# A change to a kernel

A Trainium2 kernel in Tile for eight cores. Each change is traced through the code before it is run; then its result is given, and at the end why.

## The reference

~~~python
import numpy as np
import jax
import jax.numpy as jnp
def _softmax(x, axis=-1):
    return jax.nn.softmax(x, axis=axis)
def _gelu(x):
    return jax.nn.gelu(x, approximate=True)
def _silu(x):
    return jax.nn.silu(x)
def _sigmoid(x):
    return jax.nn.sigmoid(x)
def _layernorm(x, axis=-1, eps=1e-05):
    m = jnp.mean(x, axis=axis, keepdims=True)
    v = jnp.var(x, axis=axis, keepdims=True)
    return (x - m) / jnp.sqrt(v + eps)
def _scatter_add(tgt, idx, src, axis=0):
    return tgt.at[idx].add(src)
def _segment_sum(src, seg, n):
    return jax.ops.segment_sum(src, seg, n)
kernel_name = 'mk_sandwich_d1_jaxref_r4_263028'
def setup_float32(seed: int=0):
    np.random.seed(seed)
    _w = jnp.asarray
    def _L0_attn_setup():
        import jax, jax.numpy as jnp
        import numpy as np
        B, S, DM = (2, 512, 512)
        H, KVH, HD = (16, 4, 128)
        REP = H // KVH
        ROPE_BASE = 10000.0
        EPS = 1e-06
        def _rope_tables(seq_len, dim):
            inv_freq = 1.0 / ROPE_BASE ** (jnp.arange(0, dim, 2, dtype=jnp.float32) / dim)
            t = jnp.arange(seq_len, dtype=jnp.float32)
            freqs = jnp.outer(t, inv_freq)
            emb = jnp.concatenate([freqs, freqs], -1)
            return (jnp.cos(emb), jnp.sin(emb))
        def _rotate_half(x):
            d = x.shape[-1] // 2
            return jnp.concatenate([-x[..., d:], x[..., :d]], axis=-1)
        key = jax.random.key(0)
        k0, k1, k2, k3, k4 = jax.random.split(key, 5)
        w = lambda k, o, i: jax.random.normal(k, (o, i), jnp.float32) * (1.0 / np.sqrt(i))
        return {'x': jax.random.normal(k0, (B, S, DM), jnp.float32), 'Wq': w(k1, H * HD, DM), 'Wk': w(k2, KVH * HD, DM), 'Wv': w(k3, KVH * HD, DM), 'Wo': w(k4, DM, H * HD)}
    _L0_attn_in = _L0_attn_setup()
    def _L0_ffn_setup():
        import jax, jax.numpy as jnp
        import numpy as np
        def _sparsify_2to4(h):
            B, S, I = h.shape
            g = h.reshape(B, S, I // 4, 4)
            a = jnp.abs(g)
            _, idx = jax.lax.top_k(a, 2)
            pos = jnp.arange(4)
            mask = (pos == idx[..., 0:1]) | (pos == idx[..., 1:2])
            return (g * mask.astype(g.dtype)).reshape(B, S, I)
        key = jax.random.key(0)
        k1, k2, k3, k4 = jax.random.split(key, 4)
        B, S, H, I = (4, 512, 512, 2048)
        x = jax.random.normal(k1, (B, S, H), dtype=jnp.float32)
        w_gate = jax.random.normal(k2, (H, I), dtype=jnp.float32) / np.sqrt(H)
        w_up = jax.random.normal(k3, (H, I), dtype=jnp.float32) / np.sqrt(H)
        w_down = jax.random.normal(k4, (I, H), dtype=jnp.float32) / np.sqrt(I)
        return {'x': x, 'w_gate': w_gate, 'w_up': w_up, 'w_down': w_down}
    _L0_ffn_in = _L0_ffn_setup()
    _d = {'L0_attn_x': _L0_attn_in['x'], 'L0_attn_Wq': _L0_attn_in['Wq'], 'L0_attn_Wk': _L0_attn_in['Wk'], 'L0_attn_Wv': _L0_attn_in['Wv'], 'L0_attn_Wo': _L0_attn_in['Wo'], 'L0_ffn_w_gate': _L0_ffn_in['w_gate'], 'L0_ffn_w_up': _L0_ffn_in['w_up'], 'L0_ffn_w_down': _L0_ffn_in['w_down']}
    _x0 = _d['L0_attn_x']
    _d['L0_attn_x'] = jax.random.normal(jax.random.fold_in(jax.random.key(0), 1), (2, 1024, 512), dtype=_x0.dtype)
    del _x0
    return _d
def reference_float32(L0_attn_x, L0_attn_Wq, L0_attn_Wk, L0_attn_Wv, L0_attn_Wo, L0_ffn_w_gate, L0_ffn_w_up, L0_ffn_w_down):
    def _L0_attn_ref(x, Wq, Wk, Wv, Wo):
        import jax, jax.numpy as jnp
        import numpy as np
        B, S, DM = (2, 512, 512)
        H, KVH, HD = (16, 4, 128)
        REP = H // KVH
        ROPE_BASE = 10000.0
        EPS = 1e-06
        def _rope_tables(seq_len, dim):
            inv_freq = 1.0 / ROPE_BASE ** (jnp.arange(0, dim, 2, dtype=jnp.float32) / dim)
            t = jnp.arange(seq_len, dtype=jnp.float32)
            freqs = jnp.outer(t, inv_freq)
            emb = jnp.concatenate([freqs, freqs], -1)
            return (jnp.cos(emb), jnp.sin(emb))
        def _rotate_half(x):
            d = x.shape[-1] // 2
            return jnp.concatenate([-x[..., d:], x[..., :d]], axis=-1)
        bsz, seq_len, _ = x.shape
        q = (x @ Wq.T).reshape(bsz, seq_len, H, HD).transpose(0, 2, 1, 3)
        k = (x @ Wk.T).reshape(bsz, seq_len, KVH, HD).transpose(0, 2, 1, 3)
        v = (x @ Wv.T).reshape(bsz, seq_len, KVH, HD).transpose(0, 2, 1, 3)
        cos, sin = _rope_tables(seq_len, HD)
        cos, sin = (cos[None, None], sin[None, None])
        q = q * cos + _rotate_half(q) * sin
        k = k * cos + _rotate_half(k) * sin
        k = jnp.repeat(k, REP, axis=1)
        v = jnp.repeat(v, REP, axis=1)
        qf = jax.nn.elu(q) + 1.0
        kf = jax.nn.elu(k) + 1.0
        qf_t = qf.transpose(2, 0, 1, 3)
        kf_t = kf.transpose(2, 0, 1, 3)
        v_t = v.transpose(2, 0, 1, 3)
        def step(carry, inp):
            state, z = carry
            q_s, k_s, v_s = inp
            state = state + k_s[..., :, None] * v_s[..., None, :]
            z = z + k_s
            num = jnp.einsum('bhe,bhed->bhd', q_s, state)
            den = jnp.einsum('bhe,bhe->bh', q_s, z)[..., None] + EPS
            return ((state, z), num / den)
        init = (jnp.zeros((bsz, H, HD, HD), x.dtype), jnp.zeros((bsz, H, HD), x.dtype))
        _, out = jax.lax.scan(step, init, (qf_t, kf_t, v_t))
        out = out.transpose(1, 0, 2, 3).reshape(bsz, seq_len, H * HD)
        return out @ Wo.T
    def _L0_ffn_ref(x, w_gate, w_up, w_down):
        import jax, jax.numpy as jnp
        import numpy as np
        def _sparsify_2to4(h):
            B, S, I = h.shape
            g = h.reshape(B, S, I // 4, 4)
            a = jnp.abs(g)
            _, idx = jax.lax.top_k(a, 2)
            pos = jnp.arange(4)
            mask = (pos == idx[..., 0:1]) | (pos == idx[..., 1:2])
            return (g * mask.astype(g.dtype)).reshape(B, S, I)
        h = jax.nn.silu(jnp.einsum('bsh,hi->bsi', x, w_gate)) * jnp.einsum('bsh,hi->bsi', x, w_up)
        h_sparse = _sparsify_2to4(h)
        return jnp.einsum('bsi,ih->bsh', h_sparse, w_down)
    x = L0_attn_x
    x = x + _layernorm(_L0_attn_ref(_layernorm(x, axis=-1), L0_attn_Wq, L0_attn_Wk, L0_attn_Wv, L0_attn_Wo), axis=-1)
    x = x + _layernorm(_L0_ffn_ref(_layernorm(x, axis=-1), L0_ffn_w_gate, L0_ffn_w_up, L0_ffn_w_down), axis=-1)
    return x
_drawn_inputs = setup_float32
def setup_float32(seed=0):
    import zlib
    import numpy as np
    out = dict(_drawn_inputs(seed))
    spreads = {}
    factors = {}
    for name, (base, spread) in spreads.items():
        noise = np.random.default_rng([zlib.crc32(name.encode()), seed]).standard_normal(out[name].shape)
        drawn = base * np.exp(spread * noise) if base else spread * noise
        out[name] = jnp.asarray(drawn.astype(out[name].dtype))
    for name, factor in factors.items():
        out[name] = (out[name] * factor).astype(out[name].dtype)
    return out
def setup_inputs():
    return {k: jnp.asarray(v).astype(jnp.bfloat16) for k, v in setup_float32(0).items()}
def reference(**inputs):
    out = reference_float32(**{k: v.astype(jnp.float32) for k, v in inputs.items()})
    return jax.tree.map(lambda v: v.astype(jnp.bfloat16), out)
~~~

## The kernel

This version passes the check below.

~~~python
import numpy as np
import ml_dtypes
import concourse.bass as bass
from concourse import mybir
from concourse.libnrt import (
    PhysicalAddress,
    get_dma_mask_from_physical,
    logical_to_physical_core_id,
)
BF = mybir.dt.bfloat16
F32 = mybir.dt.float32
U16 = mybir.dt.uint16
ALU = mybir.AluOpType
ACTF = mybir.ActivationFunctionType
POOL = mybir.EngineType.Pool
S = 1024
D = 512
NH = 4
HD = 128
NT = 4
HSCALE = 2.0**-40
def input_shard_spec():
    g = ("core_b", "hbm")
    return {
        "L0_attn_x": ("core_a", None, None),
        "L0_attn_Wq": (g, None),
        "L0_attn_Wk": (g, None),
        "L0_attn_Wv": (g, None),
        "L0_attn_Wo": (None, g),
    }
def _rope_tables():
    inv = 1.0 / 10000.0 ** (np.arange(0, HD, 2, dtype=np.float32) / HD)
    fr = np.outer(np.arange(S, dtype=np.float32), inv.astype(np.float32)).T
    cos, sin = np.cos(fr), np.sin(fr)
    c = np.concatenate([cos, cos], 0)
    s = np.concatenate([sin, -sin], 0)
    return c.astype(ml_dtypes.bfloat16), s.astype(ml_dtypes.bfloat16)
def _arm_rank(arm):
    return arm.logical % 8, arm.logical - arm.logical % 8
def _peer(arm, rank):
    _, base = _arm_rank(arm)
    phys = logical_to_physical_core_id(base + rank, arm.node_id_4, trn_type="TRN2")
    me = int(arm) % 128
    return PhysicalAddress.from_phys(phys, node_id=arm.node_id_4), get_dma_mask_from_physical(me, phys)
def kernel(tc, ins, outs):
    nc = tc.nc
    V, A, G, PE, SP = nc.vector, nc.scalar, nc.gpsimd, nc.tensor, nc.sync
    x, wq, wk, wv, wo = (ins["L0_attn_" + n] for n in ("x", "Wq", "Wk", "Wv", "Wo"))
    wg, wu, wd = (ins["L0_ffn_w_" + n] for n in ("gate", "up", "down"))
    out = outs[0]
    cos_np, sin_np = _rope_tables()
    cos_d = nc.inline_tensor(cos_np, name="rope_cos")
    sin_d = nc.inline_tensor(sin_np, name="rope_sin")
    idn_d = nc.inline_tensor(np.eye(128).astype(ml_dtypes.bfloat16), name="ident")
    pid = nc.sync.partition_id()
    j_own = pid % 4
    with (
        tc.tile_pool(name="const", bufs=1) as cp,
        tc.tile_pool(name="work", bufs=2) as wp,
        tc.tile_pool(name="work1", bufs=1) as w1,
        tc.tile_pool(name="small", bufs=4) as sp_,
        tc.tile_pool(name="psum", bufs=5, space=bass.MemoryType.PSUM) as pp,
        tc.tile_pool(name="psum_n", bufs=1, space=bass.MemoryType.PSUM) as ppn,
        tc.tile_pool(name="psum_s", bufs=1, space=bass.MemoryType.PSUM) as pps,
    ):
        def ps(shape, dt=F32):
            return pp.tile(shape, dt, name="ps", tag="ps")
        R = [cp.tile([128, 4, D], BF, name=f"recv{h}") for h in range(2)]
        O = [cp.tile([128, 8, D], BF, name=f"outall{h}") for h in range(2)]
        for h in range(2):
            G.memset(O[h][:], 0.0)
        xs = cp.tile([128, 8, D], BF, name="xs")
        xt = x[0, :, :].rearrange("(t p) d -> p t d", p=128)
        wk_sb = cp.tile([128, D], BF, name="wk_sb")
        wv_sb = cp.tile([128, D], BF, name="wv_sb")
        wq_sb = cp.tile([128, 4, D], BF, name="wq_sb")
        wo_sb = cp.tile([128, 4, 512], BF, name="wo_sb")
        idn = cp.tile([128, 128], BF, name="idn")
        cos = cp.tile([128, S], BF, name="cos")
        sin = cp.tile([128, S], BF, name="sin")
        SP.dma_start(out=xs[:, 0:2, :], in_=xt[:, 0:2, :])
        A.dma_start(out=idn[:], in_=idn_d[:, :])
        SP.dma_start(out=xs[:, 2:4, :], in_=xt[:, 2:4, :])
        A.dma_start(out=wk_sb[:], in_=wk[:, :])
        SP.dma_start(out=wq_sb[:], in_=wq[:, :].rearrange("(o p) d -> p o d", p=128))
        SP.dma_start(out=wv_sb[:], in_=wv[:, :])
        SP.dma_start(out=cos[:], in_=cos_d[:, :])
        SP.dma_start(out=sin[:], in_=sin_d[:, :])
        SP.dma_start(out=wo_sb[:], in_=wo[:, :].rearrange("(o p) d -> p o d", p=128))
        SP.dma_start(out=xs[:, 4:8, :], in_=xt[:, 4:8, :])
        xo = cp.tile([128, 2, D], BF, name="xo")
        for h in range(2):
            SP.dma_start(out=xo[:, h, :], in_=x[0, bass.ds(j_own * 128 + h * 512, 128), :])
        wg_sb = cp.tile([128, 4, 2048], BF, name="wg_sb")
        wu_sb = cp.tile([128, 4, 2048], BF, name="wu_sb")
        wd_sb = cp.tile([128, 4, 4, D], BF, name="wd_sb")
        SP.dma_start(out=wg_sb[:], in_=wg[:, :].rearrange("(k p) i -> p k i", p=128))
        SP.dma_start(out=wu_sb[:], in_=wu[:, :].rearrange("(k p) i -> p k i", p=128))
        SP.dma_start(out=wd_sb[:], in_=wd[:, :].rearrange("(b p j) d -> p b j d", p=128, j=4))
        mhalf = cp.tile([128, 1], F32, name="mhalf")
        V.memset(mhalf[:], -0.5)
        cc = tc.collective(
            replica_groups=[list(range(8))],
            shared_outs=[R[0][:], R[1][:], O[0][:], O[1][:]],
            sems=6,
        )
        with cc as cc:
            _body(tc, nc, locals(), ps, out)
def _body(tc, nc, L, ps, out):
    V, A, G, PE, SP = nc.vector, nc.scalar, nc.gpsimd, nc.tensor, nc.sync
    cp, wp, w1, sp_, pps, ppn, cc = L["cp"], L["wp"], L["w1"], L["sp_"], L["pps"], L["ppn"], L["cc"]
    xs, xo, R, O = L["xs"], L["xo"], L["R"], L["O"]
    idn, cos, sin = (L[n] for n in ("idn", "cos", "sin"))
    wg_sb, wu_sb, wd_sb = L["wg_sb"], L["wu_sb"], L["wd_sb"]
    def wtrans(name, blocks):
        n = len(blocks(0))
        dst = cp.tile([128, 4, n * 128], BF, name=name)
        if n == 1:
            p = ps([128, 4, 128], BF)
            for k in range(4):
                PE.transpose(p[:, k, :], blocks(k)[0], idn[:])
            A.copy(dst[:].rearrange("p k o -> p (k o)"), p[:].rearrange("p k o -> p (k o)"))
        else:
            for k in range(4):
                p = ps([128, n, 128], BF)
                for i, b in enumerate(blocks(k)):
                    PE.transpose(p[:, i, :], b, idn[:])
                A.copy(dst[:, k, :], p[:].rearrange("p k o -> p (k o)"))
        return dst
    xnT = [cp.tile([128, 4, 512], BF, name=f"xnT{h}") for h in range(2)]
    def stats(src):
        st = sp_.tile([128, 6], F32, name="st")
        V.bn_stats(st[:], src)
        mv = sp_.tile([128, 2], F32, name="mv")
        V.bn_aggr(mv[:], st[:])
        return mv
    def rstd(mv, eps=1e-5):
        r = sp_.tile([128, 1], F32, name="rstd")
        ve = sp_.tile([128, 1], F32, name="ve")
        V.tensor_scalar(ve[:], mv[:, 1:2], eps, None, op0=ALU.add)
        G.tensor_tensor(r[:], ve[:], L["mhalf"][:], op=ALU.pow)
        return r
    def norm_T(src, dst):
        mv = stats(src)
        r = rstd(mv)
        xn = wp.tile([128, D], BF, name="xn")
        V.tensor_scalar(xn[:], src, mv[:, 0:1], r[:], op0=ALU.subtract, op1=ALU.mult)
        p = ps([128, 4, 128], BF)
        for k in range(4):
            PE.transpose(p[:, k, :], xn[:, k * 128 : (k + 1) * 128], idn[:])
        A.copy(dst, p[:])
    def ln_half(h):
        for t in range(NT):
            norm_T(xs[:, h * NT + t, :], xnT[h][:, :, t * 128 : (t + 1) * 128])
    wkT = wtrans("wkT", lambda k: [L["wk_sb"][:, k * 128 : (k + 1) * 128]])
    ln_half(0)
    wqT = wtrans("wqT", lambda k: [L["wq_sb"][:, o, k * 128 : (k + 1) * 128] for o in range(4)])
    wvT = wtrans("wvT", lambda k: [L["wv_sb"][:, k * 128 : (k + 1) * 128]])
    woT = wtrans("woT", lambda k: [L["wo_sb"][:, o, k * 128 : (k + 1) * 128] for o in range(4)])
    S_ps = pps.tile([128, 129], F32, name="S_ps")
    S_sb = [cp.tile([128, 129], BF, name=f"S_sb{c}") for c in range(7)]
    def features(h, lhs, n, dst):
        q = wp.tile([128, n, 512], BF, name="q_raw", tag="q_raw")
        for i in range(n):
            p = ps([128, 512])
            for k in range(4):
                PE.matmul(p[:], lhsT=lhs(i, k), rhs=xnT[h][:, k, :], start=k == 0, stop=k == 3)
            A.copy(q[:, i, :], p[:])
        sl = slice(h * 512, (h + 1) * 512)
        bc = lambda t, lo, hi: t[lo:hi, sl].unsqueeze(1).to_broadcast([hi - lo, n, 512])
        a = wp.tile([128, n, 512], BF, name="ra", tag="ra")
        b = wp.tile([128, n, 512], BF, name="rb", tag="rb")
        V.tensor_tensor(a[:], q[:], bc(cos, 0, 128), op=ALU.mult)
        V.tensor_tensor(b[0:64], q[64:128], bc(sin, 64, 128), op=ALU.mult)
        V.tensor_tensor(b[64:128], q[0:64], bc(sin, 0, 64), op=ALU.mult)
        r = wp.tile([128, n, 512], BF, name="rr", tag="rr")
        V.tensor_tensor(r[:], a[:], b[:], op=ALU.add)
        e, rl = q, a
        A.activation(e[:], r[:], ACTF.Exp)
        A.activation(rl[:], r[:], ACTF.Relu)
        V.tensor_scalar(e[:], e[:], 1.0, None, op0=ALU.min)
        V.tensor_tensor(dst, e[:], rl[:], op=ALU.add)
    def attention_half(h):
        kT = cp.tile([128, 512], BF, name=f"kT{h}")
        features(h, lambda i, k: wkT[:, k, :], 1, kT[:].unsqueeze(1))
        p = ps([128, 4, 128])
        v = cp.tile([128, 4, 129], BF, name=f"v{h}")
        G.memset(v[:, :, 128:129], 1.0)
        for t in range(NT):
            for k in range(4):
                PE.matmul(p[:, t, :], lhsT=xnT[h][:, k, t * 128 : (t + 1) * 128], rhs=wvT[:, k, :], start=k == 0, stop=k == 3)
        A.copy(v[:, :, 0:128], p[:])
        kk = cp.tile([128, 4, 128], BF, name=f"kk{h}")
        p = ps([128, 4, 128], BF)
        for t in range(NT):
            PE.transpose(p[:, t, :], kT[:, t * 128 : (t + 1) * 128], idn[:])
        A.copy(kk[:], p[:])
        qf = cp.tile([128, NH, 512], BF, name=f"qf{h}")
        for hp in range(2):
            features(h, lambda i, k: wqT[:, k, (2 * hp + i) * 128 : (2 * hp + i + 1) * 128], 2, qf[:, 2 * hp : 2 * hp + 2, :])
        part = cp.tile([128, 4, D], BF, name=f"part{h}")
        for t in range(NT):
            c = h * NT + t
            ts_ = slice(t * 128, (t + 1) * 128)
            s_ps = ps([128, NH, 128])
            PE.matmul(s_ps[:], lhsT=kT[:, ts_], rhs=qf[:, :, ts_], start=True, stop=True)
            s_raw = wp.tile([128, NH, 128], BF, name="s_raw")
            A.copy(s_raw[:], s_ps[:])
            sc = wp.tile([128, NH, 128], BF, name="sc")
            G.affine_select(sc[:], s_raw[:], pattern=[[0, NH], [1, 128]], compare_op=ALU.is_ge, fill=0.0, base=0, channel_multiplier=-1)
            nd = ppn.tile([128, 2, 512], F32, name="nd")
            for i in range(NH):
                o = nd[:, i // 2, (i % 2) * 129 : (i % 2 + 1) * 129]
                if c > 0:
                    PE.matmul(o, lhsT=qf[:, i, ts_], rhs=S_sb[c - 1][:], start=True, stop=False)
                PE.matmul(o, lhsT=sc[:, i, :], rhs=v[:, t, :], start=c == 0, stop=True)
            nd4 = nd[:, :, 0:258].rearrange("p a (b e) -> p a b e", e=129)
            rd = sp_.tile([128, 2, 2, 1], F32, name="rd")
            V.tensor_scalar(rd[:], nd4[:, :, :, 128:129], 1e-6, None, op0=ALU.add)
            V.reciprocal(rd[:], rd[:])
            on = wp.tile([128, 2, 2, 128], BF, name="on")
            V.tensor_tensor(on[:], nd4[:, :, :, 0:128], rd[:].to_broadcast([128, 2, 2, 128]), op=ALU.mult)
            if c < 7:
                PE.matmul(S_ps[:], lhsT=kk[:, t, :], rhs=v[:, t, :], start=c == 0, stop=c == 6, skip_group_check=True)
                V.tensor_copy(S_sb[c][:], S_ps[:])
            o_ps = ps([128, NH, 128], BF)
            for i in range(NH):
                PE.transpose(o_ps[:, i, :], on[:, i // 2, i % 2, :], idn[:])
            oT = wp.tile([128, NH, 128], BF, name="oT")
            A.copy(oT[:], o_ps[:])
            y = ps([128, D])
            for hb in range(NH):
                PE.matmul(y[:], lhsT=oT[:, hb, :], rhs=woT[:, hb, :], start=hb == 0, stop=hb == NH - 1)
            A.copy(part[:, t, :], y[:])
        for arm in tc.SwitchCoreId([POOL], n=256):
            me, _ = _arm_rank(arm)
            tr = []
            for j in range(4):
                pa, mask = _peer(arm, me // 4 * 4 + j)
                assert mask >> (4 * j) & 0xF == 0xF
                tr.append(
                    bass.RemoteDMATransfer(
                        dma_engine_mask=0xF << (4 * j),
                        srcs=[part[:, j, :]],
                        dsts=[bass.Dst(R[h][:, me % 4, :], rid=pa.rid, pnc=pa.pnc, write_sem=cc.sems[h].sem)],
                        alu_op=bass.HOSTGEN_ALU_COPY,
                    )
                )
            cc.remote_dma_fused(tr)
        cc.wait_inc(cc.sems[h], 16, acquire=[R[h][:]])
    def ffn_unit(u):
        y01 = w1.tile([128, 2, D], F32, name="y01")
        V.tensor_tensor(y01[:], R[u][:, 0:2, :], R[u][:, 2:4, :], op=ALU.add)
        y = w1.tile([128, D], F32, name="ysum")
        V.tensor_tensor(y[:], y01[:, 0, :], y01[:, 1, :], op=ALU.add)
        mv = stats(y[:])
        r = rstd(mv)
        V.tensor_scalar(y[:], y[:], mv[:, 0:1], r[:], op0=ALU.subtract, op1=ALU.mult)
        x2 = cp.tile([128, D], F32, name=f"x2_{u}")
        V.tensor_tensor(x2[:], y[:], xo[:, u, :], op=ALU.add)
        x2T = cp.tile([128, 4, 128], BF, name=f"x2T{u}")
        norm_T(x2[:], x2T[:])
        d = ps([128, D])
        for b in range(4):
            gt, up = ps([128, 4, 128]), ps([128, 4, 128])
            for w, dst in ((wg_sb, gt), (wu_sb, up)):
                for j in range(4):
                    for k in range(4):
                        PE.matmul(dst[:, j, :], lhsT=w[:, k, bass.ds(b * 512 + j, 128, step=4)], rhs=x2T[:, k, :], start=k == 0, stop=k == 3)
            sg = wp.tile([128, 4, 128], BF, name="sg")
            A.activation(sg[:], gt[:], ACTF.Silu)
            hh = wp.tile([128, 4, 128], BF, name="hh")
            V.scalar_tensor_tensor(hh[:], up[:], HSCALE, sg[:], op0=ALU.mult, op1=ALU.mult)
            key = wp.tile([128, 4, 128], U16, name="key")
            hb = hh[:].bitcast(U16)
            for j in range(4):
                V.tensor_scalar(key[:, j, :], hb[:, j, :], 2, 3 - j, op0=ALU.logical_shift_left, op1=ALU.bitwise_or)
            k4 = key[:].rearrange("p (a b) t -> p a b t", b=2)
            hi = wp.tile([128, 2, 128], U16, name="hi")
            lo = wp.tile([128, 2, 128], U16, name="lo")
            V.tensor_tensor(hi[:], k4[:, :, 0, :], k4[:, :, 1, :], op=ALU.max)
            V.tensor_tensor(lo[:], k4[:, :, 0, :], k4[:, :, 1, :], op=ALU.min)
            t1 = wp.tile([128, 128], U16, name="t1")
            t2 = wp.tile([128, 128], U16, name="t2")
            V.tensor_tensor(t1[:], hi[:, 0, :], hi[:, 1, :], op=ALU.min)
            V.tensor_tensor(t2[:], lo[:, 0, :], lo[:, 1, :], op=ALU.max)
            V.tensor_tensor(t1[:], t1[:], t2[:], op=ALU.max)
            m = wp.tile([128, 4, 128], BF, name="mask")
            V.tensor_tensor(m[:], key[:], t1[:].unsqueeze(1).to_broadcast([128, 4, 128]), op=ALU.is_ge)
            hm = wp.tile([128, 4, 128], BF, name="hm")
            V.tensor_tensor(hm[:], hh[:], m[:], op=ALU.mult)
            for j in range(4):
                PE.matmul(d[:], lhsT=hm[:, j, :], rhs=wd_sb[:, b, j, :], start=b == 0 and j == 0, stop=b == 3 and j == 3)
        mv = stats(d[:])
        r = rstd(mv, 1e-5 * HSCALE**2)
        dn = w1.tile([128, D], F32, name="dn")
        V.tensor_scalar(dn[:], d[:], mv[:, 0:1], r[:], op0=ALU.subtract, op1=ALU.mult)
        o = cp.tile([128, D], BF, name=f"o{u}")
        V.tensor_tensor(o[:], dn[:], x2[:], op=ALU.add)
        sa, sb = cc.sems[2 + 2 * u], cc.sems[3 + 2 * u]
        for arm in tc.SwitchCoreId([POOL], n=256):
            me, _ = _arm_rank(arm)
            pa, mask = _peer(arm, 0)
            cc.remote_dma_fused(
                [
                    bass.RemoteDMATransfer(
                        dma_engine_mask=mask,
                        srcs=[o[:]],
                        dsts=[bass.Dst(O[u][:, me, :], rid=pa.rid, pnc=pa.pnc, write_sem=(sa if me < 4 else sb).sem)],
                        alu_op=bass.HOSTGEN_ALU_COPY,
                    )
                ]
            )
            if me == 0:
                cc.wait_inc(sa, 4 * 16, acquire=[O[u][:, 0:4, :]])
                cc.wait_inc(sb, 4 * 8, acquire=[O[u][:, 4:8, :]])
        for b in range(2):
            SP.dma_start(
                out=out[b, u * 512 : (u + 1) * 512, :].rearrange("(j p) d -> p j d", p=128),
                in_=O[u][:, 4 * b : 4 * b + 4, :],
            )
    attention_half(0)
    ln_half(1)
    attention_half(1)
    ffn_unit(0)
    ffn_unit(1)
~~~

## The check

Each version is built for the chip and then run in the instruction-level simulator with its race detector on. The run must end, and the outputs must be finite and agree with the reference within bounds. A version can fail by a data race, a semaphore race, a deadlock, NaN or inf, wrong values, a read of memory that it has not written, or a refusal by the build. The simulator fills memory that was never written with NaN and refuses most reads of bytes that still belong to an earlier tile. Tile gives a tile its slot at its first write; tiles of one tag take their slots in the order in which the code first writes them, while other ready work may be reordered; a deadlock over slots is found when the kernel is built.

## Change 1, to the kernel above

~~~diff
--- before.py
+++ after.py
@@ -17,7 +17,7 @@
 D = 512
 NH = 4
 HD = 128
-NT = 4
+NT = 8
 HSCALE = 2.0**-40
 def input_shard_spec():
     g = ("core_b", "hbm")
@@ -31,10 +31,9 @@
 def _rope_tables():
     inv = 1.0 / 10000.0 ** (np.arange(0, HD, 2, dtype=np.float32) / HD)
     fr = np.outer(np.arange(S, dtype=np.float32), inv.astype(np.float32)).T
-    cos, sin = np.cos(fr), np.sin(fr)
-    c = np.concatenate([cos, cos], 0)
-    s = np.concatenate([sin, -sin], 0)
-    return c.astype(ml_dtypes.bfloat16), s.astype(ml_dtypes.bfloat16)
+    c = np.concatenate([np.cos(fr)] * 2, 0).reshape(HD, 8, 1, 128)
+    s = np.concatenate([np.sin(fr), -np.sin(fr)], 0).reshape(HD, 8, 1, 128)
+    return np.concatenate([c, s], 2).astype(ml_dtypes.bfloat16)
 def _arm_rank(arm):
     return arm.logical % 8, arm.logical - arm.logical % 8
 def _peer(arm, rank):
@@ -44,90 +43,75 @@
     return PhysicalAddress.from_phys(phys, node_id=arm.node_id_4), get_dma_mask_from_physical(me, phys)
 def kernel(tc, ins, outs):
     nc = tc.nc
-    V, A, G, PE, SP = nc.vector, nc.scalar, nc.gpsimd, nc.tensor, nc.sync
+    V, A, G, SP = nc.vector, nc.scalar, nc.gpsimd, nc.sync
     x, wq, wk, wv, wo = (ins["L0_attn_" + n] for n in ("x", "Wq", "Wk", "Wv", "Wo"))
     wg, wu, wd = (ins["L0_ffn_w_" + n] for n in ("gate", "up", "down"))
-    out = outs[0]
-    cos_np, sin_np = _rope_tables()
-    cos_d = nc.inline_tensor(cos_np, name="rope_cos")
-    sin_d = nc.inline_tensor(sin_np, name="rope_sin")
+    rope_d = nc.inline_tensor(_rope_tables(), name="rope")
     idn_d = nc.inline_tensor(np.eye(128).astype(ml_dtypes.bfloat16), name="ident")
     pid = nc.sync.partition_id()
     j_own = pid % 4
     with (
         tc.tile_pool(name="const", bufs=1) as cp,
         tc.tile_pool(name="work", bufs=2) as wp,
-        tc.tile_pool(name="work1", bufs=1) as w1,
         tc.tile_pool(name="small", bufs=4) as sp_,
-        tc.tile_pool(name="psum", bufs=5, space=bass.MemoryType.PSUM) as pp,
-        tc.tile_pool(name="psum_n", bufs=1, space=bass.MemoryType.PSUM) as ppn,
-        tc.tile_pool(name="psum_s", bufs=1, space=bass.MemoryType.PSUM) as pps,
+        tc.tile_pool(name="psum", bufs=1, space=bass.MemoryType.PSUM) as pp,
+        tc.tile_pool(name="psum_m", bufs=3, space=bass.MemoryType.PSUM) as pm,
     ):
-        def ps(shape, dt=F32):
-            return pp.tile(shape, dt, name="ps", tag="ps")
         R = [cp.tile([128, 4, D], BF, name=f"recv{h}") for h in range(2)]
         O = [cp.tile([128, 8, D], BF, name=f"outall{h}") for h in range(2)]
+        mhalf = cp.tile([128, 1], F32, name="mhalf")
+        V.memset(mhalf[:], -0.5)
         for h in range(2):
-            G.memset(O[h][:], 0.0)
-        xs = cp.tile([128, 8, D], BF, name="xs")
+            V.memset(O[h][:], 0.0)
+        xs = cp.tile([128, NT, D], BF, name="xs")
         xt = x[0, :, :].rearrange("(t p) d -> p t d", p=128)
-        wk_sb = cp.tile([128, D], BF, name="wk_sb")
-        wv_sb = cp.tile([128, D], BF, name="wv_sb")
+        wkv_sb = cp.tile([128, 2, D], BF, name="wkv_sb")
         wq_sb = cp.tile([128, 4, D], BF, name="wq_sb")
-        wo_sb = cp.tile([128, 4, 512], BF, name="wo_sb")
+        wo_sb = cp.tile([128, 4, D], BF, name="wo_sb")
         idn = cp.tile([128, 128], BF, name="idn")
-        cos = cp.tile([128, S], BF, name="cos")
-        sin = cp.tile([128, S], BF, name="sin")
-        SP.dma_start(out=xs[:, 0:2, :], in_=xt[:, 0:2, :])
-        A.dma_start(out=idn[:], in_=idn_d[:, :])
-        SP.dma_start(out=xs[:, 2:4, :], in_=xt[:, 2:4, :])
-        A.dma_start(out=wk_sb[:], in_=wk[:, :])
-        SP.dma_start(out=wq_sb[:], in_=wq[:, :].rearrange("(o p) d -> p o d", p=128))
-        SP.dma_start(out=wv_sb[:], in_=wv[:, :])
-        SP.dma_start(out=cos[:], in_=cos_d[:, :])
-        SP.dma_start(out=sin[:], in_=sin_d[:, :])
-        SP.dma_start(out=wo_sb[:], in_=wo[:, :].rearrange("(o p) d -> p o d", p=128))
-        SP.dma_start(out=xs[:, 4:8, :], in_=xt[:, 4:8, :])
+        rope = cp.tile([128, NT, 2, 128], BF, name="rope_sb")
         xo = cp.tile([128, 2, D], BF, name="xo")
-        for h in range(2):
-            SP.dma_start(out=xo[:, h, :], in_=x[0, bass.ds(j_own * 128 + h * 512, 128), :])
         wg_sb = cp.tile([128, 4, 2048], BF, name="wg_sb")
         wu_sb = cp.tile([128, 4, 2048], BF, name="wu_sb")
         wd_sb = cp.tile([128, 4, 4, D], BF, name="wd_sb")
-        SP.dma_start(out=wg_sb[:], in_=wg[:, :].rearrange("(k p) i -> p k i", p=128))
-        SP.dma_start(out=wu_sb[:], in_=wu[:, :].rearrange("(k p) i -> p k i", p=128))
-        SP.dma_start(out=wd_sb[:], in_=wd[:, :].rearrange("(b p j) d -> p b j d", p=128, j=4))
-        mhalf = cp.tile([128, 1], F32, name="mhalf")
-        V.memset(mhalf[:], -0.5)
-        cc = tc.collective(
+        wqr = wq[:, :].rearrange("(o p) d -> p o d", p=128)
+        SP.dma_start(out=xs[:, 0, :], in_=xt[:, 0, :])
+        A.dma_start(out=idn[:], in_=idn_d[:, :])
+        SP.dma_start(out=wkv_sb[:, 0, :], in_=wk[:, :])
+        A.dma_start(out=wkv_sb[:, 1, :], in_=wv[:, :])
+        SP.dma_start(out=wq_sb[:], in_=wqr)
+        A.dma_start(out=xs[:, 1, :], in_=xt[:, 1, :])
+        SP.dma_start(out=rope[:, 0:2], in_=rope_d[:, 0:2])
+        SP.dma_start(out=xs[:, 2:4, :], in_=xt[:, 2:4, :])
+        SP.dma_start(out=wo_sb[:], in_=wo[:, :].rearrange("(o p) d -> p o d", p=128))
+        SP.dma_start(out=rope[:, 2:8], in_=rope_d[:, 2:8])
+        SP.dma_start(out=xs[:, 4:8, :], in_=xt[:, 4:8, :])
+        for h in range(2):
+            SP.dma_start(out=xo[:, h, :], in_=x[0, bass.ds(j_own * 128 + h * 512, 128), :])
+        for q in range(2):
+            hs = slice(q * 1024, (q + 1) * 1024)
+            SP.dma_start(out=wg_sb[:, :, hs], in_=wg[:, hs].rearrange("(k p) i -> p k i", p=128))
+            SP.dma_start(out=wu_sb[:, :, hs], in_=wu[:, hs].rearrange("(k p) i -> p k i", p=128))
+        wdr = wd[:, :].rearrange("(b p j) d -> p b j d", p=128, j=4)
+        for q in range(2):
+            SP.dma_start(out=wd_sb[:, 2 * q : 2 * q + 2], in_=wdr[:, 2 * q : 2 * q + 2])
+        with tc.collective(
             replica_groups=[list(range(8))],
             shared_outs=[R[0][:], R[1][:], O[0][:], O[1][:]],
             sems=6,
-        )
-        with cc as cc:
-            _body(tc, nc, locals(), ps, out)
-def _body(tc, nc, L, ps, out):
+        ) as cc:
+            ET = mybir.EngineType
+            with tc.manual_schedule(engines={ET.PE, ET.DVE, ET.Activation, ET.Pool}):
+                _body(tc, nc, locals(), outs[0])
+def _body(tc, nc, L, out):
     V, A, G, PE, SP = nc.vector, nc.scalar, nc.gpsimd, nc.tensor, nc.sync
-    cp, wp, w1, sp_, pps, ppn, cc = L["cp"], L["wp"], L["w1"], L["sp_"], L["pps"], L["ppn"], L["cc"]
-    xs, xo, R, O = L["xs"], L["xo"], L["R"], L["O"]
-    idn, cos, sin = (L[n] for n in ("idn", "cos", "sin"))
-    wg_sb, wu_sb, wd_sb = L["wg_sb"], L["wu_sb"], L["wd_sb"]
-    def wtrans(name, blocks):
-        n = len(blocks(0))
-        dst = cp.tile([128, 4, n * 128], BF, name=name)
-        if n == 1:
-            p = ps([128, 4, 128], BF)
-            for k in range(4):
-                PE.transpose(p[:, k, :], blocks(k)[0], idn[:])
-            A.copy(dst[:].rearrange("p k o -> p (k o)"), p[:].rearrange("p k o -> p (k o)"))
-        else:
-            for k in range(4):
-                p = ps([128, n, 128], BF)
-                for i, b in enumerate(blocks(k)):
-                    PE.transpose(p[:, i, :], b, idn[:])
-                A.copy(dst[:, k, :], p[:].rearrange("p k o -> p (k o)"))
-        return dst
-    xnT = [cp.tile([128, 4, 512], BF, name=f"xnT{h}") for h in range(2)]
+    cp, wp, sp_, pp, pm, cc = (L[n] for n in ("cp", "wp", "sp_", "pp", "pm", "cc"))
+    xs, xo, R, O, idn, rope = (L[n] for n in ("xs", "xo", "R", "O", "idn", "rope"))
+    wg_sb, wu_sb, wd_sb, mhalf = (L[n] for n in ("wg_sb", "wu_sb", "wd_sb", "mhalf"))
+    def ps(shape, dt=F32):
+        return pm.tile(shape, dt, name="m", tag="m")
+    def wide(i):
+        return pp.tile([128, 2, 512], F32, name="wide", tag=f"wide{i % 2}")
     def stats(src):
         st = sp_.tile([128, 6], F32, name="st")
         V.bn_stats(st[:], src)
@@ -138,100 +122,131 @@
         r = sp_.tile([128, 1], F32, name="rstd")
         ve = sp_.tile([128, 1], F32, name="ve")
         V.tensor_scalar(ve[:], mv[:, 1:2], eps, None, op0=ALU.add)
-        G.tensor_tensor(r[:], ve[:], L["mhalf"][:], op=ALU.pow)
+        G.tensor_tensor(r[:], ve[:], mhalf[:], op=ALU.pow)
         return r
-    def norm_T(src, dst):
+    def ln(src, eps=1e-5):
         mv = stats(src)
-        r = rstd(mv)
+        return mv, rstd(mv, eps)
+    def apply(src, mr):
+        mv, r = mr
         xn = wp.tile([128, D], BF, name="xn")
         V.tensor_scalar(xn[:], src, mv[:, 0:1], r[:], op0=ALU.subtract, op1=ALU.mult)
+        return xn
+    def transpose4(xn, dst):
         p = ps([128, 4, 128], BF)
         for k in range(4):
             PE.transpose(p[:, k, :], xn[:, k * 128 : (k + 1) * 128], idn[:])
         A.copy(dst, p[:])
-    def ln_half(h):
-        for t in range(NT):
-            norm_T(xs[:, h * NT + t, :], xnT[h][:, :, t * 128 : (t + 1) * 128])
-    wkT = wtrans("wkT", lambda k: [L["wk_sb"][:, k * 128 : (k + 1) * 128]])
-    ln_half(0)
-    wqT = wtrans("wqT", lambda k: [L["wq_sb"][:, o, k * 128 : (k + 1) * 128] for o in range(4)])
-    wvT = wtrans("wvT", lambda k: [L["wv_sb"][:, k * 128 : (k + 1) * 128]])
-    woT = wtrans("woT", lambda k: [L["wo_sb"][:, o, k * 128 : (k + 1) * 128] for o in range(4)])
-    S_ps = pps.tile([128, 129], F32, name="S_ps")
-    S_sb = [cp.tile([128, 129], BF, name=f"S_sb{c}") for c in range(7)]
-    def features(h, lhs, n, dst):
-        q = wp.tile([128, n, 512], BF, name="q_raw", tag="q_raw")
-        for i in range(n):
-            p = ps([128, 512])
+    def norm_add(src, mr, res, dst):
+        mv, r = mr
+        nb = sp_.tile([128, 1], F32, name="nb")
+        V.scalar_tensor_tensor(nb[:], mv[:, 0:1], -1.0, r[:], op0=ALU.mult, op1=ALU.mult)
+        t = wp.tile([128, D], F32, name="resb")
+        A.activation(t[:], res, ACTF.Identity, bias=nb[:])
+        V.scalar_tensor_tensor(dst, src, r[:], t[:], op0=ALU.mult, op1=ALU.add)
+    def wtrans(name, src, n):
+        dst = cp.tile([128, 4, n, 128], BF, name=name)
+        g = 8 // n
+        for k0 in range(0, 4, g):
+            p = ps([128, 8, 128], BF)
+            for i in range(8):
+                k, o = k0 + i // n, i % n
+                PE.transpose(p[:, i, :], src[:, o, k * 128 : (k + 1) * 128], idn[:])
+            A.copy(dst[:, k0 : k0 + g].rearrange("p k o c -> p (k o c)"), p[:].rearrange("p i c -> p (i c)"))
+        return dst
+    xnT = [cp.tile([128, 4, 128], BF, name=f"xnT{i}") for i in range(2)]
+    raw = [cp.tile([128, 6 * 128 + 1], BF, name=f"raw{i}") for i in range(3)]
+    for t in raw:
+        G.memset(t[:, 768:769], 1.0)
+    f = [cp.tile([128, 5, 128], BF, name=f"f{i}") for i in range(2)]
+    part = [cp.tile([128, 4, D], BF, name=f"part{h}") for h in range(2)]
+    S_ps = pp.tile([128, 129], F32, name="S_ps", tag="acc")
+    st = {}
+    def s_stats(i):
+        st["mr", i] = ln(xs[:, i, :])
+    def s_xT(i):
+        transpose4(apply(xs[:, i, :], st["mr", i]), xnT[i % 2][:])
+    def s_proj(i):
+        p = wide(0)
+        st["p", i] = p
+        xT = xnT[i % 2]
+        for o in range(4):
             for k in range(4):
-                PE.matmul(p[:], lhsT=lhs(i, k), rhs=xnT[h][:, k, :], start=k == 0, stop=k == 3)
-            A.copy(q[:, i, :], p[:])
-        sl = slice(h * 512, (h + 1) * 512)
-        bc = lambda t, lo, hi: t[lo:hi, sl].unsqueeze(1).to_broadcast([hi - lo, n, 512])
-        a = wp.tile([128, n, 512], BF, name="ra", tag="ra")
-        b = wp.tile([128, n, 512], BF, name="rb", tag="rb")
-        V.tensor_tensor(a[:], q[:], bc(cos, 0, 128), op=ALU.mult)
-        V.tensor_tensor(b[0:64], q[64:128], bc(sin, 64, 128), op=ALU.mult)
-        V.tensor_tensor(b[64:128], q[0:64], bc(sin, 0, 64), op=ALU.mult)
-        r = wp.tile([128, n, 512], BF, name="rr", tag="rr")
+                PE.matmul(p[:, 0, o * 128 : (o + 1) * 128], lhsT=wqT[:, k, o, :], rhs=xT[:, k, :], start=k == 0, stop=k == 3)
+        for k in range(4):
+            PE.matmul(p[:, 1, 0:128], lhsT=wkvT[:, k, 0, :], rhs=xT[:, k, :], start=k == 0, stop=k == 3)
+        for k in range(4):
+            PE.matmul(p[:, 1, 128:256], lhsT=xT[:, k, :], rhs=wkvT[:, k, 1, :], start=k == 0, stop=k == 3)
+    def s_evac(i):
+        A.copy(raw[i % 3][:, 0:768], st["p", i][:].rearrange("p a c -> p (a c)")[:, 0:768])
+    def s_rope(i):
+        q = raw[i % 3][:, 0:640].rearrange("p (o t) -> p o t", t=128)
+        bc = lambda n, lo, hi: rope[lo:hi, i, n, :].unsqueeze(1).to_broadcast([hi - lo, 5, 128])
+        a = wp.tile([128, 5, 128], BF, name="ra")
+        b = wp.tile([128, 5, 128], BF, name="rb")
+        V.tensor_tensor(a[:], q, bc(0, 0, 128), op=ALU.mult)
+        V.tensor_tensor(b[0:64], q[64:128], bc(1, 64, 128), op=ALU.mult)
+        V.tensor_tensor(b[64:128], q[0:64], bc(1, 0, 64), op=ALU.mult)
+        r = wp.tile([128, 5, 128], BF, name="rr")
         V.tensor_tensor(r[:], a[:], b[:], op=ALU.add)
-        e, rl = q, a
+        e = wp.tile([128, 5, 128], BF, name="re")
         A.activation(e[:], r[:], ACTF.Exp)
-        A.activation(rl[:], r[:], ACTF.Relu)
+        rl = wp.tile([128, 5, 128], BF, name="rl")
+        V.tensor_scalar(rl[:], r[:], 0.0, None, op0=ALU.max)
+        st["e", i] = e, rl
+    def s_feat(i):
+        e, rl = st["e", i]
         V.tensor_scalar(e[:], e[:], 1.0, None, op0=ALU.min)
-        V.tensor_tensor(dst, e[:], rl[:], op=ALU.add)
-    def attention_half(h):
-        kT = cp.tile([128, 512], BF, name=f"kT{h}")
-        features(h, lambda i, k: wkT[:, k, :], 1, kT[:].unsqueeze(1))
+        V.tensor_tensor(f[i % 2][:], e[:], rl[:], op=ALU.add)
+    def s_score(i):
+        t = f[i % 2]
         p = ps([128, 4, 128])
-        v = cp.tile([128, 4, 129], BF, name=f"v{h}")
-        G.memset(v[:, :, 128:129], 1.0)
-        for t in range(NT):
-            for k in range(4):
-                PE.matmul(p[:, t, :], lhsT=xnT[h][:, k, t * 128 : (t + 1) * 128], rhs=wvT[:, k, :], start=k == 0, stop=k == 3)
-        A.copy(v[:, :, 0:128], p[:])
-        kk = cp.tile([128, 4, 128], BF, name=f"kk{h}")
-        p = ps([128, 4, 128], BF)
-        for t in range(NT):
-            PE.transpose(p[:, t, :], kT[:, t * 128 : (t + 1) * 128], idn[:])
+        PE.matmul(p[:], lhsT=t[:, 4, :], rhs=t[:, 0:4, :], start=True, stop=True)
+        s_raw = wp.tile([128, 4, 128], BF, name="s_raw")
+        A.copy(s_raw[:], p[:])
+        sc = wp.tile([128, 4, 128], BF, name="sc")
+        G.affine_select(sc[:], s_raw[:], pattern=[[0, 4], [1, 128]], compare_op=ALU.is_ge, fill=0.0, base=0, channel_multiplier=-1)
+        st["sc", i] = sc
+    def s_kk(i):
+        if i == NT - 1:
+            return
+        p = ps([128, 128], BF)
+        PE.transpose(p[:], f[i % 2][:, 4, :], idn[:])
+        kk = wp.tile([128, 128], BF, name="kk")
         A.copy(kk[:], p[:])
-        qf = cp.tile([128, NH, 512], BF, name=f"qf{h}")
-        for hp in range(2):
-            features(h, lambda i, k: wqT[:, k, (2 * hp + i) * 128 : (2 * hp + i + 1) * 128], 2, qf[:, 2 * hp : 2 * hp + 2, :])
-        part = cp.tile([128, 4, D], BF, name=f"part{h}")
-        for t in range(NT):
-            c = h * NT + t
-            ts_ = slice(t * 128, (t + 1) * 128)
-            s_ps = ps([128, NH, 128])
-            PE.matmul(s_ps[:], lhsT=kT[:, ts_], rhs=qf[:, :, ts_], start=True, stop=True)
-            s_raw = wp.tile([128, NH, 128], BF, name="s_raw")
-            A.copy(s_raw[:], s_ps[:])
-            sc = wp.tile([128, NH, 128], BF, name="sc")
-            G.affine_select(sc[:], s_raw[:], pattern=[[0, NH], [1, 128]], compare_op=ALU.is_ge, fill=0.0, base=0, channel_multiplier=-1)
-            nd = ppn.tile([128, 2, 512], F32, name="nd")
-            for i in range(NH):
-                o = nd[:, i // 2, (i % 2) * 129 : (i % 2 + 1) * 129]
-                if c > 0:
-                    PE.matmul(o, lhsT=qf[:, i, ts_], rhs=S_sb[c - 1][:], start=True, stop=False)
-                PE.matmul(o, lhsT=sc[:, i, :], rhs=v[:, t, :], start=c == 0, stop=True)
-            nd4 = nd[:, :, 0:258].rearrange("p a (b e) -> p a b e", e=129)
-            rd = sp_.tile([128, 2, 2, 1], F32, name="rd")
-            V.tensor_scalar(rd[:], nd4[:, :, :, 128:129], 1e-6, None, op0=ALU.add)
-            V.reciprocal(rd[:], rd[:])
-            on = wp.tile([128, 2, 2, 128], BF, name="on")
-            V.tensor_tensor(on[:], nd4[:, :, :, 0:128], rd[:].to_broadcast([128, 2, 2, 128]), op=ALU.mult)
-            if c < 7:
-                PE.matmul(S_ps[:], lhsT=kk[:, t, :], rhs=v[:, t, :], start=c == 0, stop=c == 6, skip_group_check=True)
-                V.tensor_copy(S_sb[c][:], S_ps[:])
-            o_ps = ps([128, NH, 128], BF)
-            for i in range(NH):
-                PE.transpose(o_ps[:, i, :], on[:, i // 2, i % 2, :], idn[:])
-            oT = wp.tile([128, NH, 128], BF, name="oT")
-            A.copy(oT[:], o_ps[:])
-            y = ps([128, D])
-            for hb in range(NH):
-                PE.matmul(y[:], lhsT=oT[:, hb, :], rhs=woT[:, hb, :], start=hb == 0, stop=hb == NH - 1)
-            A.copy(part[:, t, :], y[:])
+        st["kk", i] = kk
+    def s_av(i):
+        v = raw[i % 3][:, 640:769]
+        if i < NT - 1:
+            PE.matmul(S_ps[:], lhsT=st["kk", i][:], rhs=v, start=i == 0, stop=i == NT - 2, skip_group_check=True)
+            Sb = wp.tile([128, 129], BF, name="S_sb")
+            st["S", i] = Sb
+            V.tensor_copy(Sb[:], S_ps[:])
+        nd = wide(1)
+        for h in range(4):
+            o = nd[:, h // 2, (h % 2) * 129 : (h % 2 + 1) * 129]
+            if i > 0:
+                PE.matmul(o, lhsT=f[i % 2][:, h, :], rhs=st["S", i - 1][:], start=True, stop=False)
+            PE.matmul(o, lhsT=st["sc", i][:, h, :], rhs=v, start=i == 0, stop=True)
+        st["nd", i] = nd
+    def s_on(i):
+        nd4 = st["nd", i][:, :, 0:258].rearrange("p a (b e) -> p a b e", e=129)
+        rd = sp_.tile([128, 2, 2, 1], F32, name="rd")
+        V.tensor_scalar(rd[:], nd4[:, :, :, 128:129], 1e-6, None, op0=ALU.add)
+        V.reciprocal(rd[:], rd[:])
+        on = wp.tile([128, 2, 2, 128], BF, name="on")
+        V.tensor_tensor(on[:], nd4[:, :, :, 0:128], rd[:].to_broadcast([128, 2, 2, 128]), op=ALU.mult)
+        st["on", i] = on
+    def s_oT(i):
+        oT = wp.tile([128, 4, 128], BF, name="oT")
+        transpose4(st["on", i][:].rearrange("p a b e -> p (a b e)"), oT[:])
+        st["oT", i] = oT
+    def s_wo(i):
+        y = ps([128, D])
+        for hb in range(4):
+            PE.matmul(y[:], lhsT=st["oT", i][:, hb, :], rhs=woT[:, :, hb, :].rearrange("p k c -> p k c"), start=hb == 0, stop=hb == 3)
+        A.copy(part[i // 4][:, i % 4, :], y[:])
+    def send_part(h):
         for arm in tc.SwitchCoreId([POOL], n=256):
             me, _ = _arm_rank(arm)
             tr = []
@@ -241,62 +256,65 @@
                 tr.append(
                     bass.RemoteDMATransfer(
                         dma_engine_mask=0xF << (4 * j),
-                        srcs=[part[:, j, :]],
+                        srcs=[part[h][:, j, :]],
                         dsts=[bass.Dst(R[h][:, me % 4, :], rid=pa.rid, pnc=pa.pnc, write_sem=cc.sems[h].sem)],
                         alu_op=bass.HOSTGEN_ALU_COPY,
                     )
                 )
             cc.remote_dma_fused(tr)
+    def wait_part(h):
         cc.wait_inc(cc.sems[h], 16, acquire=[R[h][:]])
-    def ffn_unit(u):
-        y01 = w1.tile([128, 2, D], F32, name="y01")
-        V.tensor_tensor(y01[:], R[u][:, 0:2, :], R[u][:, 2:4, :], op=ALU.add)
-        y = w1.tile([128, D], F32, name="ysum")
-        V.tensor_tensor(y[:], y01[:, 0, :], y01[:, 1, :], op=ALU.add)
-        mv = stats(y[:])
-        r = rstd(mv)
-        V.tensor_scalar(y[:], y[:], mv[:, 0:1], r[:], op0=ALU.subtract, op1=ALU.mult)
-        x2 = cp.tile([128, D], F32, name=f"x2_{u}")
-        V.tensor_tensor(x2[:], y[:], xo[:, u, :], op=ALU.add)
-        x2T = cp.tile([128, 4, 128], BF, name=f"x2T{u}")
-        norm_T(x2[:], x2T[:])
-        d = ps([128, D])
-        for b in range(4):
-            gt, up = ps([128, 4, 128]), ps([128, 4, 128])
-            for w, dst in ((wg_sb, gt), (wu_sb, up)):
-                for j in range(4):
-                    for k in range(4):
-                        PE.matmul(dst[:, j, :], lhsT=w[:, k, bass.ds(b * 512 + j, 128, step=4)], rhs=x2T[:, k, :], start=k == 0, stop=k == 3)
-            sg = wp.tile([128, 4, 128], BF, name="sg")
-            A.activation(sg[:], gt[:], ACTF.Silu)
-            hh = wp.tile([128, 4, 128], BF, name="hh")
-            V.scalar_tensor_tensor(hh[:], up[:], HSCALE, sg[:], op0=ALU.mult, op1=ALU.mult)
-            key = wp.tile([128, 4, 128], U16, name="key")
-            hb = hh[:].bitcast(U16)
+    x2 = [cp.tile([128, D], F32, name=f"x2_{u}") for u in range(2)]
+    x2T = [cp.tile([128, 4, 128], BF, name=f"x2T{u}") for u in range(2)]
+    def u_ln2(u):
+        y = ps([128, D])
+        for j in range(4):
+            PE.matmul(y[:], lhsT=idn[:], rhs=R[u][:, j, :], start=j == 0, stop=j == 3)
+        norm_add(y[:], ln(y[:]), xo[:, u, :], x2[u][:])
+        st["mr2", u] = ln(x2[u][:])
+    def u_ln3(u):
+        transpose4(apply(x2[u][:], st["mr2", u]), x2T[u][:])
+    def u_gu(u, b):
+        gu = wide(b)
+        st["gu", u, b] = gu
+        for w, n in ((wg_sb, 0), (wu_sb, 1)):
             for j in range(4):
-                V.tensor_scalar(key[:, j, :], hb[:, j, :], 2, 3 - j, op0=ALU.logical_shift_left, op1=ALU.bitwise_or)
-            k4 = key[:].rearrange("p (a b) t -> p a b t", b=2)
-            hi = wp.tile([128, 2, 128], U16, name="hi")
-            lo = wp.tile([128, 2, 128], U16, name="lo")
-            V.tensor_tensor(hi[:], k4[:, :, 0, :], k4[:, :, 1, :], op=ALU.max)
-            V.tensor_tensor(lo[:], k4[:, :, 0, :], k4[:, :, 1, :], op=ALU.min)
-            t1 = wp.tile([128, 128], U16, name="t1")
-            t2 = wp.tile([128, 128], U16, name="t2")
-            V.tensor_tensor(t1[:], hi[:, 0, :], hi[:, 1, :], op=ALU.min)
-            V.tensor_tensor(t2[:], lo[:, 0, :], lo[:, 1, :], op=ALU.max)
-            V.tensor_tensor(t1[:], t1[:], t2[:], op=ALU.max)
-            m = wp.tile([128, 4, 128], BF, name="mask")
-            V.tensor_tensor(m[:], key[:], t1[:].unsqueeze(1).to_broadcast([128, 4, 128]), op=ALU.is_ge)
-            hm = wp.tile([128, 4, 128], BF, name="hm")
-            V.tensor_tensor(hm[:], hh[:], m[:], op=ALU.mult)
-            for j in range(4):
-                PE.matmul(d[:], lhsT=hm[:, j, :], rhs=wd_sb[:, b, j, :], start=b == 0 and j == 0, stop=b == 3 and j == 3)
-        mv = stats(d[:])
-        r = rstd(mv, 1e-5 * HSCALE**2)
-        dn = w1.tile([128, D], F32, name="dn")
-        V.tensor_scalar(dn[:], d[:], mv[:, 0:1], r[:], op0=ALU.subtract, op1=ALU.mult)
+                for k in range(4):
+                    PE.matmul(gu[:, n, j * 128 : (j + 1) * 128], lhsT=w[:, k, bass.ds(b * 512 + j, 128, step=4)], rhs=x2T[u][:, k, :], start=k == 0, stop=k == 3)
+    def u_sel(u, b):
+        gu = st["gu", u, b][:].rearrange("p n (j t) -> p n j t", t=128)
+        sg = wp.tile([128, 4, 128], BF, name="sg")
+        A.activation(sg[:], gu[:, 0], ACTF.Silu)
+        hh = wp.tile([128, 4, 128], BF, name="hh")
+        V.scalar_tensor_tensor(hh[:], gu[:, 1], HSCALE, sg[:], op0=ALU.mult, op1=ALU.mult)
+        key = wp.tile([128, 4, 128], U16, name="key")
+        hb = hh[:].bitcast(U16)
+        for j in range(4):
+            V.tensor_scalar(key[:, j, :], hb[:, j, :], 2, 3 - j, op0=ALU.logical_shift_left, op1=ALU.bitwise_or)
+        hi = wp.tile([128, 2, 128], U16, name="hi")
+        lo = wp.tile([128, 2, 128], U16, name="lo")
+        V.tensor_tensor(hi[:], key[:, 0:2, :], key[:, 2:4, :], op=ALU.max)
+        V.tensor_tensor(lo[:], key[:, 0:2, :], key[:, 2:4, :], op=ALU.min)
+        t1 = wp.tile([128, 128], U16, name="t1")
+        t2 = wp.tile([128, 128], U16, name="t2")
+        V.tensor_tensor(t1[:], hi[:, 0, :], hi[:, 1, :], op=ALU.min)
+        V.tensor_tensor(t2[:], lo[:, 0, :], lo[:, 1, :], op=ALU.max)
+        V.tensor_tensor(t1[:], t1[:], t2[:], op=ALU.max)
+        m = wp.tile([128, 4, 128], BF, name="mask")
+        V.tensor_tensor(m[:], key[:], t1[:].unsqueeze(1).to_broadcast([128, 4, 128]), op=ALU.is_ge)
+        hm = wp.tile([128, 4, 128], BF, name="hm")
+        V.tensor_tensor(hm[:], hh[:], m[:], op=ALU.mult)
+        st["hm", u, b] = hm
+    def u_down(u, b):
+        if b == 0:
+            st["d", u] = ps([128, D]) if u else pp.tile([128, D], F32, name="d0", tag="acc")
+        d = st["d", u]
+        for j in range(4):
+            PE.matmul(d[:], lhsT=st["hm", u, b][:, j, :], rhs=wd_sb[:, b, j, :], start=b == 0 and j == 0, stop=b == 3 and j == 3)
+    def u_out(u):
+        d = st["d", u]
         o = cp.tile([128, D], BF, name=f"o{u}")
-        V.tensor_tensor(o[:], dn[:], x2[:], op=ALU.add)
+        norm_add(d[:], ln(d[:], 1e-5 * HSCALE**2), x2[u][:], o[:])
         sa, sb = cc.sems[2 + 2 * u], cc.sems[3 + 2 * u]
         for arm in tc.SwitchCoreId([POOL], n=256):
             me, _ = _arm_rank(arm)
@@ -311,6 +329,10 @@
                     )
                 ]
             )
+    def u_store(u):
+        sa, sb = cc.sems[2 + 2 * u], cc.sems[3 + 2 * u]
+        for arm in tc.SwitchCoreId([POOL], n=256):
+            me, _ = _arm_rank(arm)
             if me == 0:
                 cc.wait_inc(sa, 4 * 16, acquire=[O[u][:, 0:4, :]])
                 cc.wait_inc(sb, 4 * 8, acquire=[O[u][:, 4:8, :]])
@@ -319,8 +341,71 @@
                 out=out[b, u * 512 : (u + 1) * 512, :].rearrange("(j p) d -> p j d", p=128),
                 in_=O[u][:, 4 * b : 4 * b + 4, :],
             )
-    attention_half(0)
-    ln_half(1)
-    attention_half(1)
-    ffn_unit(0)
-    ffn_unit(1)
+    s_stats(0)
+    wkvT = wtrans("wkvT", L["wkv_sb"], 2)
+    wqT = wtrans("wqT", L["wq_sb"], 4)
+    s_xT(0)
+    s_stats(1)
+    for i in range(NT + 2):
+        if 0 <= i - 2:
+            s_on(i - 2)
+        if 0 <= i - 1 < NT:
+            s_feat(i - 1)
+        if i < NT:
+            s_proj(i)
+            s_evac(i)
+        if i == 0:
+            woT = wtrans("woT", L["wo_sb"], 4)
+        if i == 8:
+            u_gu(0, 0)
+            u_sel(0, 0)
+        if i == 9:
+            u_gu(0, 1)
+            u_down(0, 0)
+            u_sel(0, 1)
+        if 0 <= i - 2:
+            s_oT(i - 2)
+        if 0 <= i - 1 < NT:
+            s_score(i - 1)
+        if i + 1 < NT:
+            s_xT(i + 1)
+        if 0 <= i - 1 < NT:
+            s_kk(i - 1)
+        if i + 2 < NT:
+            s_stats(i + 2)
+        if 0 <= i - 2:
+            s_wo(i - 2)
+        if i < NT:
+            s_rope(i)
+        if 0 <= i - 1 < NT:
+            s_av(i - 1)
+        if i == 5:
+            send_part(0)
+        if i == 6:
+            wait_part(0)
+            u_ln2(0)
+        if i == 7:
+            u_ln3(0)
+    send_part(1)
+    u_gu(0, 2)
+    u_down(0, 1)
+    u_sel(0, 2)
+    u_gu(0, 3)
+    u_down(0, 2)
+    u_sel(0, 3)
+    wait_part(1)
+    u_ln2(1)
+    u_ln3(1)
+    u_down(0, 3)
+    u_gu(1, 0)
+    u_out(0)
+    u_sel(1, 0)
+    for b in range(1, 4):
+        u_gu(1, b)
+        u_down(1, b - 1)
+        u_sel(1, b)
+        if b == 2:
+            u_store(0)
+    u_down(1, 3)
+    u_out(1)
+    u_store(1)
~~~

### Trace

1. Hunks in order.
   - Constants: `NT` goes from 4 to 8. The rope tables merge into one [128, 8, 2, 128] array.
   - Pools: `psum` bufs=1 has tags `wide0`, `wide1`, `acc`; `psum_m` bufs=3 has tag `m`; `work1` is gone.
   - Loads: `wkv_sb` is merged, weights are split into halves, and the memset of `O` moves to V.
   - `tc.manual_schedule` covers PE, DVE, Activation and Pool.
   - Helpers: `ln`, `apply`, `transpose4`, `norm_add`, and `wtrans` with a four-dimensional destination.
   - Attention becomes per-tile stages with rings `xnT`(2), `raw`(3), `f`(2), and `S_sb` in `wp`.
   - `s_wo` indexes `woT` differently.
   - FFN: the R sum is done by identity matmuls, key pairing changes, and `u_store` is split off `u_out`.
   - A hand-written stage order ends the body.

2. PSUM total. `wide0` and `wide1` are [128, 2, 512] fp32, two banks each; `acc` takes one and `m` three. 2+2+1+3 = 8 banks, exactly the eight that exist. A bf16 [128, 8, 128] tile in `wtrans` is 2048 bytes, one bank. It fits.

3. Does the single `acc` slot stall? `S_ps` is last written and copied by `s_av(6)` in trip 7, since `s_av(7)` skips the state update. `d0` is first written by `u_down(0, 0)` in trip 9. Program order closes it.

4. Does a wide tile wait on a later read?
   - `wide0`: `s_proj(i)` is followed at once by `s_evac(i)`. Trip 8's `u_gu(0, 0)` comes after `s_evac(7)`.
   - `wide1`: `nd` of tile 7 is written in trip 8 and read by `s_on(7)` at the top of trip 9, before `u_gu(0, 1)`.
   - Later, `u_gu(0, 2)` follows `u_sel(0, 0)`, and `u_gu(1, 0)` follows `u_sel(0, 2)`.
   No tile is requested before its predecessor's last reader in code order.

5. SBUF rings.
   - `raw[i % 3]`: trip 3 evacuates into slot 0, whose v columns were last read by `s_av(0)` in trip 1.
   - `f[i % 2]`: `s_feat(2)` in trip 3 overwrites slot 0, last read by `s_av(0)` in trip 1.
   - `xnT`: `s_xT(i + 1)` writes the slot read by `s_proj(i - 1)`.
   - `S_sb`, bufs=2: `s_av(i)` writes S_i and then reads S_{i-1}; S_{i+1} takes the slot of S_{i-1} one trip later.
   - `mr`: `s_stats(i + 2)` in trip i is consumed in trip i+1, within four buffers.
   - `hm`: `u_down(0, 1)` stands before `u_sel(0, 3)`, and `u_down(0, 3)` before `u_sel(1, 1)`.
   All hold.

6. Layout of `raw`. Bank 0 holds four q blocks, columns 0:512; bank 1 holds k at 512:640 and v at 640:768. Column 768 is set to 1.0 by `G.memset(t[:, 768:769], 1.0)`, and `s_evac` writes only 0:768. `v = raw[...][:, 640:769]` is 129 wide and fully written. The rope products pair `q[64:128]` with `rope[64:128]`, the -sin rows, giving the right half-rotation and the same start quadrant for both SBUF inputs, as the Trainium skill's VectorE page advises.

7. Do the accumulation groups of `nd` disturb each other? Two heads share a bank, each opening with `start`, which clears the has-written bits of the bank as the skill's PSUM page states. Each head's second matmul comes before the next head's first, so no open group is cleared. `S_ps` has its own bank.

8. Weight transposes, by index. In `wtrans`, i gives `k, o = k0 + i // n, i % n`, and the source is `src[:, o, k * 128 : (k + 1) * 128]`. So `dst[:, k, o, :]` has column block k of the source on partitions and row block o along the free axis.
   - `wqT[:, k, o, :]`: input block k on partitions, head o along free. `s_proj` uses exactly that.
   - `wkvT[:, k, 0, :]` and `wkvT[:, k, 1, :]`: k and v, correct.
   - `woT`: `wo_sb` comes from `"(o p) d -> p o d"`, so rows are output features (block o) and columns are the core's 4 heads times 128 (block k = head). Hence `woT[:, head, o, :]`.

9. Which index does `s_wo` use? It is `rhs=woT[:, :, hb, :].rearrange("p k c -> p k c")` with `lhsT=st["oT", i][:, hb, :]`. `oT[:, hb, :]` is head hb, from `on` flattened as (a b e), head = 2a+b. The rhs needed is `woT[:, hb, :, :]`, head hb and all four output blocks. The code instead fixes o = hb and sweeps k. The rearrange is an identity and changes nothing.

10. Numbers for hb = 1: output columns 0:128 receive o_1 times the transpose of Wo[128:256, 0:128]. The correct block is Wo[0:128, 128:256]. Only k = o = hb blocks agree. Since both sides are 4 × 128, the shape is still 512 columns, so the square extents hide it. Could a transposed load compensate? `wo[:, :].rearrange("(o p) d -> p o d", p=128)` is unchanged from before, where the rhs was `woT[:, hb, :]` with k = hb. Nothing compensates.

11. Effect: `part`, then `R`, then `y` hold a wrongly mixed projection. After layer norm it is added at unit scale to x, so the error is of order one nearly everywhere. Values stay finite: the denominator is a sum of positive features plus 1e-6, and the variance has eps.

12. Remaining places.
   - Pairing keys (0,2) and (1,3) still yields the second largest by min of maxima against max of minima.
   - The R sum by identity matmul reads `R` after `wait_part`, with 16 increments as before.
   - `send_part(0)` in trip 5 follows `s_wo(3)`; `send_part(1)` follows `s_wo(7)` in trip 9.
   - `u_store` waits 4*16 and 4*8 on sems fed by `u_out`, earlier on every core, so no cross-core cycle appears.
   - `norm_add` computes src·r − mean·r + res, correct; HSCALE of 2^-40 leaves mean·r near ordinary size.
   - Pool touches no PSUM: `rstd` and `affine_select` work in SBUF.

13. Weighing: slots, banks, waits and operands show no cycle or illegal access in the printed lines. The swapped head and output-block indices in `s_wo` are certain on every schedule and corrupt the attention output. The forecast is a run that ends with finite but wrong values.

Verdict before the run: it gives wrong values (chance of passing: 4 in 100).

### Result

The version gave wrong values.

~~~text
AssertionError: relative error 9.486620e-01 > 2e-2
assert 0.9486620310886696 < 0.02
~~~

## Trying a fix

Steps 8 to 10 already found this fault: `s_wo` takes `woT[:, :, hb, :]`, which fixes the output block and sweeps the head, where head `hb` needs `woT[:, hb, :, :]`. The relative error of 0.9487 against 2e-2 fits the order-one error of step 11. A repair must supply the head index first.

~~~diff
--- before.py
+++ after.py
@@ -245,5 +245,5 @@
         y = ps([128, D])
         for hb in range(4):
-            PE.matmul(y[:], lhsT=st["oT", i][:, hb, :], rhs=woT[:, :, hb, :].rearrange("p k c -> p k c"), start=hb == 0, stop=hb == 3)
+            PE.matmul(y[:], lhsT=st["oT", i][:, hb, :], rhs=woT[:, hb, :, :].rearrange("p o c -> p (o c)"), start=hb == 0, stop=hb == 3)
         A.copy(part[i // 4][:, i % 4, :], y[:])
     def send_part(h):
~~~

Each head now multiplies its own 512 contiguous columns of `woT`, in output-block order, as the former `woT[:, hb, :]` did. Shapes, banks and waits stay the same, and the run already ended without a race or deadlock. The remaining risk is a second numeric slip hidden by the first, for instance in the key pairing with ties or in `norm_add`; the other index uses in `s_proj` agree with `wtrans`. Chance of passing: 88 in 100.

The patched version passed the check.

The run confirms the index as the whole numeric fault: the patched version passes the check in the simulator and was not run on a chip. The patch cures the fault and gives up no overlap and no part of the change. The risks that the forecast names, ties in the key pairing and `norm_add`, did not show on these inputs. The printed code shows no other place to mend.

## Why change 1 failed

The deciding rule comes from the code, together with the matmul's `lhsT.T @ rhs`, which the Trainium skill states: both operands must carry the same head on their partitions. Before the change, `woT` had one merged free axis behind the head index, so `rhs=woT[:, hb, :]` could not confuse head with output block. A chip would compute the same wrong product, since the arithmetic is the program's own; not run.

The trace in hindsight. The forecast was right and by the real cause. Steps 8 and 9 decided it: the layout from `wtrans`, then the index in `s_wo`. Step 10's example holds.

Step 5 names a wrong last reader on the `f` ring. `s_av(0)` does not read `f`, since its matmul with `lhsT=f[i % 2][:, h, :]` stands under `if i > 0:`. Slot 0 is last read for tile 0 by the transpose in `s_kk(0)`. That too is in trip 1, so the slot is still free for `s_feat(2)` in trip 3.

The pass of the patched version, with the same stages otherwise, bears out the readings of slots, banks, key pairing, `norm_add` and the semaphores, in the simulator only and with none of those hunks tested alone.

To carry over. When a rewrite gives a weight tile a further axis, write down what each axis of the tile means and check every later index against it, above all where two axes have equal extents and a swap keeps the shape.
